# A change to a kernel

A Trainium2 kernel in Tile for eight cores. Each change is traced through the code before it is run; then its result is given, and at the end why.

## The inputs

From the reference program:

~~~python
kernel_name = 'mk_conv_seq_d2_conv_nchw64_dc40f8'
~~~

The reference program's inputs, by name, type and shape, before any split over the cores:

~~~text
x: bfloat16 [4, 64, 80, 80]
L0_conv_mask: bfloat16 [1, 1, 80, 80]
L1_conv_mask: bfloat16 [1, 1, 80, 80]
~~~

## The kernel

This version passes the check below.

~~~python
import numpy as np
import ml_dtypes
import concourse.bass as bass
import concourse.tile as tile
from concourse import mybir
from concourse.libnrt import PhysicalAddress, get_dma_mask_from_physical, logical_to_physical_core_id
from concourse.kernels.custom_comms.operand import DstId, remote_transfer
BF = mybir.dt.bfloat16
F32 = mybir.dt.float32
ACTF = mybir.ActivationFunctionType
ALU = mybir.AluOpType
AX = mybir.AxisListType
ET = mybir.EngineType
PSUM = bass.MemoryType.PSUM
W = 41
M0 = 42
FL = 1888
NT = 13
SC = 10.0
ESC = 1e-4
GRP = [list(range(8))]
CH = [(0, 7), (7, 14)]
SEGS = [[(0, 6), (6, 11)], [(0, 7), (7, 11)]]
XO = M0 + 42
def input_shard_spec():
    return {"x": ("core_a", None, None, None)}
def _tables():
    offs = [dy * W + dx for dy in (-1, 0, 1) for dx in (-1, 0, 1)]
    band = np.zeros((3, 128, 128), np.float32)
    for k in (-1, 0, 1):
        for m in range(128):
            for d in offs:
                r = m + d - 128 * k
                if 0 <= r < 128:
                    band[k + 1, r, m] = 1.0
    valid = np.zeros((128, 14), np.float32)
    for t in range(14):
        for p in range(128):
            y, x = divmod(128 * t + p, W)
            valid[p, t] = 0.0 if (y < 40 and x < 40) else -30000.0
    tri = np.zeros((128, 40), np.float32)
    for k in (-1, 0, 1):
        for m in range(40):
            if 0 <= m + k < 40:
                tri[m + k, m] = 1.0
    flags = np.zeros((8, 128, 1), np.float32)
    flags[3::4] = -30000.0
    return band, valid, flags, tri
def _route(arm, peers, per):
    ps = arm.pa.phys
    base = arm.logical - arm.logical % 8
    taken, res = 0, []
    for r in peers:
        pd = logical_to_physical_core_id(base + r, arm.node_id_4, trn_type="TRN2")
        free = get_dma_mask_from_physical(ps, pd) & ~taken
        mine = [e for e in range(16) if free >> e & 1][:per]
        assert len(mine) == per, (ps, pd, per)
        m = sum(1 << e for e in mine)
        taken |= m
        res.append((PhysicalAddress.from_phys(pd), m))
    return res
def _engines(arm, src, dst):
    base = arm.logical - arm.logical % 8
    a = logical_to_physical_core_id(base + src, arm.node_id_4, trn_type="TRN2")
    b = logical_to_physical_core_id(base + dst, arm.node_id_4, trn_type="TRN2")
    return bin(get_dma_mask_from_physical(a, b)).count("1")
def kernel(tc, ins, outs):
    nc = tc.nc
    x = ins["x"]
    out = outs[0]
    band_np, valid_np, flags_np, tri_np = _tables()
    d_id = nc.inline_tensor(np.eye(128).astype(ml_dtypes.bfloat16))
    d_cst = nc.inline_tensor(np.concatenate([valid_np, band_np[0], band_np[1], band_np[2], tri_np], axis=1).astype(np.float32))
    d_flag = nc.inline_tensor(flags_np.reshape(8 * 128, 1))
    pid = nc.partition_id()
    q = pid % 4
    with tc.tile_pool(name="const", bufs=1) as cp, \
         tc.tile_pool(name="img", bufs=1) as ip, \
         tc.tile_pool(name="small", bufs=2) as sp, tc.tile_pool(name="slow", bufs=1) as slp, \
         tc.tile_pool(name="pg", bufs=3, space=PSUM) as pg, \
         tc.tile_pool(name="po", bufs=1, space=PSUM) as po, \
         tc.tile_pool(name="pm", bufs=2, space=PSUM) as pm, \
         tc.manual_schedule():
        def rows41(ap, r0, n):
            return ap[:, M0 + W * r0: M0 + W * (r0 + n)].rearrange("p (a b) -> p a b", b=W)
        XX = ip.tile([128, 80, 80], BF, name="XX")
        YO = [XX, ip.tile([128, 80, 80], BF, name="XX2")]
        nc.sync.dma_start(XX[0:64, 0:40], x[0, :, 0:40, :])
        nc.scalar.dma_start(XX[0:64, 40:80], x[0, :, 40:80, :])
        nc.scalar.preload_act_table_set("natural_log_exp_and_others")
        identB = cp.tile([128, 128], BF, name="identB")
        nc.gpsimd.dma_start(identB[:], d_id[:, :])
        C = cp.tile([128, 438], F32, name="C")
        nc.gpsimd.dma_start(C[:], d_cst[:, :])
        mk = cp.tile([40, 2, 80], BF, name="mk")
        nc.sync.dma_start(mk[:, 0], ins["L0_conv_mask"][0, 0, 0:80:2, :])
        nc.sync.dma_start(mk[:, 1], ins["L1_conv_mask"][0, 0, 0:80:2, :])
        flag = cp.tile([128, 1], F32, name="flag")
        nc.gpsimd.dma_start(flag[:], d_flag[bass.ds(pid * 128, 128), :])
        VB = [C[:, 0:14]]
        tag = [0]
        bandF = [C[:, 14 + 128 * k:142 + 128 * k] for k in range(3)]
        PBs = [[ip.tile([128, FL], BF, name=f"PB{b}{v}") for v in range(2)] for b in range(2)]
        FFs = [ip.tile([128, 2, FL], BF, name=f"FF{b}") for b in range(2)]
        FRs = [ip.tile([128, 2, 1792], BF, name=f"FR{b}") for b in range(2)]
        bTs = [ip.tile([128, 14, 2, 128], BF, name=f"bT{b}") for b in range(2)]
        def segs(nm):
            return [[ip.tile([128, 14, r1 - r0, 42], BF, name=f"{nm}{b}{k}") for k, (r0, r1) in enumerate(SEGS[b])] for b in range(2)]
        As, Bs, Ds = segs("A"), segs("B"), segs("D")
        E_ = ip.tile([128, 14, SEGS[1][1][1] - SEGS[1][1][0], 42], BF, name="E")
        U_ = ip.tile([128, 14, SEGS[1][1][1] - SEGS[1][1][0], 42], BF, name="U")
        EX_ = ip.tile([128, 14, 42], BF, name="EX")
        Rs = [ip.tile([128, 11, 42], BF, name=f"R{b}") for b in range(2)]
        PLs = [ip.tile([128, 2, 451], BF, name=f"PL{b}") for b in range(2)]
        def zero_pb(e, b, v):
            P_ = PBs[b][v]
            e.memset(P_[:, 0:M0 + W], 0.0)
            e.memset(P_[:, M0 + 40 * W:FL], 0.0)
            c = 40 if v == 1 else 0
            e.memset(rows41(P_[:], 1, 39)[:, :, c:c + 1], 0.0)
        def zero_ff(e, b):
            e.memset(FFs[b][64:128, 0, FL - 1:FL], 0.0)
            e.memset(FFs[b][64:128, 1, FL - 41:FL], 0.0)
        zero_pb(nc.vector, 0, 1)
        zero_ff(nc.vector, 0)
        ones32 = cp.tile([128, 32], BF, name="ones32")
        nc.vector.memset(ones32[:], 1.0)
        o32 = cp.tile([128, 128], BF, name="o32")
        nc.vector.memset(o32[:], 0.125)
        zz = cp.tile([128, 480], BF, name="zz")
        nc.vector.memset(zz[:], 0.0)
        tiny = cp.tile([128, 1], F32, name="tiny")
        nc.vector.memset(tiny[:], 1e-20)
        zero_pb(nc.vector, 1, 1)
        zero_ff(nc.vector, 1)
        zero_pb(nc.gpsimd, 0, 0)
        zero_pb(nc.gpsimd, 1, 0)
        def zero_a(b):
            for k in range(2):
                nc.gpsimd.memset(As[b][k][:, :, :, 0:1], 0.0)
                nc.gpsimd.memset(As[b][k][:, :, :, 41:42], 0.0)
        def zero_n(b):
            nc.gpsimd.memset(Rs[b][:], 0.0)
            for k in range(2):
                nc.gpsimd.memset(Bs[b][k][0:41, 0], 0.0)
                nc.gpsimd.memset(Bs[b][k][:, 13], 0.0)
                nc.gpsimd.memset(Ds[b][k][0:1, 0], 0.0)
                for t0, _ in CH:
                    nc.gpsimd.memset(Ds[b][k][:, t0, 0, 0:1], 0.0)
            nc.gpsimd.memset(PLs[b][:], 0.0)
            if b:
                nc.gpsimd.memset(E_[:], 0.0)
                nc.gpsimd.memset(EX_[:], 0.0)
        def dei(eng, b, v, h, r0, n):
            P_ = PBs[b][v]
            eng(rows41(P_[64 * h:64 * h + 64], r0 + h, n)[:, :, (1 - v):(1 - v) + 40], XX[64 * b:64 * b + 64, 2 * r0 + h:2 * (r0 + n):2, (1 - v):80:2])
        xs = [None, None]
        nsl = [0]
        Zps = [None, None]
        def PF(b, dqs, early, ff0=nc.vector.tensor_copy):
            FF, FR, PB, bT = FFs[b], FRs[b], PBs[b], bTs[b]
            f = PB[1][0:64]
            dqs[0].dma_start(FF[64:128, 0, 0:FL - 1], PB[1][0:64, 1:FL])
            dqs[1].dma_start(FF[64:128, 1, 0:FL - W], PB[1][0:64, W:FL])
            dqs[2].dma_start(FR[0:64, 0, bass.ds(q * 410, 451)], PB[1][0:64, bass.ds(q * 410 + XO, 451)])
            if early:
                nc.gpsimd.tensor_copy(FF[0:64, 1], f)
            else:
                dqs[2].dma_start(FF[0:64, 1], f)
                dqs[2].dma_start(FR[0:64, 1], f[:, XO:XO + 1792])
            C2 = sp.tile([128, 16], F32, name="C2")
            nc.vector.memset(C2[:], 0.0)
            sq = sp.tile([128, 14, 64], F32, name="sq", bufs=1)
            pts = []
            for h in range(2):
                pt = pm.tile([128, 8, 128], BF, name="pt", tag="pm")
                pts.append(pt)
                lo, hi = 7 * h, 7 * h + 7
                for t in range(lo, hi):
                    nc.tensor.transpose(pt[:, t - lo, 0:64], PB[1][0:64, M0 + 128 * t:M0 + 128 * t + 128], identB[0:64, 0:64])
                nc.scalar.activation(sq[:, lo:hi], pt[:, 0:7, 0:64], ACTF.Square)
                if h == 1 and early:
                    nc.vector.tensor_copy(FF[0:64, 0], f)
                yield
            for h in range(2):
                lo, hi = 7 * h, 7 * h + 7
                nc.vector.reduce_sum(C2[:, 1 + lo:1 + hi], sq[:, lo:hi], axis=AX.X)
                nc.scalar.copy(bT[:, lo:hi, 1, 0:64], pts[h][:, 0:7, 0:64])
                yield
            pn = pm.tile([128, 512], F32, name="pn", tag="pm")
            for k in range(3):
                nc.tensor.matmul(pn[:, 0:14], bandF[k], C2[:, k:k + 14], start=(k == 0), stop=(k == 2))
            yield
            n2 = sp.tile([128, 14], F32, name="n2")
            nc.vector.tensor_scalar(n2[:], pn[:, 0:14], ESC * ESC, None, op0=ALU.max)
            y0 = sp.tile([128, 14], F32, name="y0")
            nc.scalar.activation(y0[:], n2[:], ACTF.Ln)
            nc.scalar.activation(y0[:], y0[:], ACTF.Exp, scale=-0.5)
            if early:
                nc.scalar.copy(FR[0:64, 1], f[:, XO:XO + 1792])
            else:
                ff0(FF[0:64, 0], f)
            yield
            ta = sp.tile([128, 14], F32, name="ta")
            nc.vector.scalar_tensor_tensor(ta[:], n2[:], -0.5, y0[:], op0=ALU.mult, op1=ALU.mult)
            nc.vector.tensor_tensor(ta[:], ta[:], y0[:], op=ALU.mult)
            nc.vector.scalar_tensor_tensor(y0[:], ta[:], 1.5, y0[:], op0=ALU.add, op1=ALU.mult)
            yield
            xn = sp.tile([128, 14], F32, name="xn")
            nc.vector.tensor_tensor(xn[:], n2[:], y0[:], op=ALU.mult)
            nsl[0] += 1
            sl = cp.tile([128, 14], F32, name=f"sl{nsl[0]}")
            xhl = sp.tile([128, 3, 2, 14], BF, name="xhl")
            nc.vector.tensor_copy(xhl[:, 1:3, 0], xn[:].unsqueeze(1).broadcast_to([128, 2, 14]))
            nc.vector.tensor_scalar(xhl[:, 0:3:2, 1], xn[:].unsqueeze(1).broadcast_to([128, 2, 14]), -1.0, None, op0=ALU.mult)
            nc.vector.tensor_tensor(xhl[:, 0, 0], xn[:], xhl[:, 1, 0], op=ALU.subtract)
            nc.vector.tensor_tensor(xhl[:, 1, 1], xhl[:, 1, 0], xn[:], op=ALU.subtract)
            nc.vector.tensor_scalar(sl[:], y0[:], SC, None, op0=ALU.mult)
            xs[b] = sl
            yield
            xp = pm.tile([84, 1024], BF, name="xp", tag="pm")
            nc.tensor.transpose(xp[:, 0:128], xhl[:].rearrange("p a b c -> p (a b c)"), identB[:])
            xr = sp.tile([84, 128], BF, name="xr")
            nc.vector.tensor_copy(xr[:], xp[:, 0:128])
            dqs[3].dma_start(FR[64:67].rearrange("r i (t f) -> r (i t) f", f=128), xr[:])
        def PR(b):
            PB, bT = PBs[b], bTs[b]
            for v in (1, 0):
                p0 = 64 if v else 0
                for h in range(2):
                    pt = pm.tile([128, 8, 128], BF, name="pt", tag="pm")
                    lo, hi = 7 * h, 7 * h + 7
                    for t in range(lo, hi):
                        nc.tensor.transpose(pt[:, t - lo, p0:128], PB[v][p0:128, M0 + 128 * t:M0 + 128 * t + 128], identB[p0:128, p0:128])
                    nc.scalar.copy(bT[:, lo:hi, v, p0:128], pt[:, 0:7, p0:128])
                    yield
        def zsum(b, s_, t0, t1):
            r0, r1 = SEGS[b][s_]
            n = 40 * (r1 - r0)
            for t in range(t0, t1):
                gq = t % 4
                nc.tensor.matmul(Zps[b][32 * gq:32 * gq + 32, 0:n].rearrange("p (a b) -> p a b", b=40), ones32[:], As[b][s_][:, t, :, 1:41], start=(t < 4), stop=(t >= 9), skip_group_check=True)
        def G(b, s_, pre=0):
            FF, FR, A = FFs[b], FRs[b], As[b][s_]
            r0, r1 = SEGS[b][s_]
            nr = r1 - r0
            def mv(i, off):
                a = FF[:, i, bass.ds(q * 410 + (M0 + off + W * r0), W * nr)]
                return a.rearrange("p (a b) -> p a b", b=W)[:, :, 0:40]
            Ps = {}
            def head(t):
                P = pg.tile([128, 512], F32, name="P")
                Pv = P[:, 0:40 * nr].rearrange("p (a b) -> p a b", b=40)
                for i, dy in enumerate((-1, 0, 1)):
                    off = dy * W - 1
                    nc.tensor.matmul(Pv, FF[:, 0, M0 + 128 * t + off:M0 + 128 * t + off + 128], mv(0, off), start=(i == 0), stop=False)
                off = -W + 1
                nc.tensor.matmul(Pv, FF[:, 1, M0 + 128 * t + off:M0 + 128 * t + off + 128], mv(1, off), start=False, stop=False)
                Ps[t] = Pv
            for t in range(pre):
                head(t)
                yield
            for t in range(NT):
                if t >= pre:
                    head(t)
                yield
                Pv = Ps.pop(t)
                nc.tensor.matmul(Pv, FR[0:67, 1, 128 * t:128 * t + 128], FR[0:67, 0, bass.ds(q * 410 + W * r0, W * nr)].rearrange("p (a b) -> p a b", b=W)[:, :, 0:40], start=False, stop=True)
                nc.scalar.activation(A[:, t, :, 1:41], Pv, ACTF.Exp, bias=VB[0][:, t:t + 1], scale=xs[b][:, t:t + 1])
                if t == 6:
                    Zps[b] = pg.tile([128, 512], F32, name="Zp", tag="z", bufs=1)
                if t in (6, 10):
                    zsum(b, s_, t - 6, t - 2)
                yield
        def N(b, s_, yq, wq, mq=None, ez=None):
            A, B, D, R = As[b][s_], Bs[b][s_], Ds[b][s_], Rs[b]
            mq = mq or nc.sync
            r0, r1 = SEGS[b][s_]
            nr = r1 - r0
            w = 20 * nr
            zsum(b, s_, 8, 13)
            nc.gpsimd.memset(A[:, 13], 0.0)
            yield
            Zh = sp.tile([128, 2 * w], BF, name=f"Zh{s_}")
            if ez is None:
                nc.scalar.copy(Zh[:], Zps[b][:, 0:2 * w])
            else:
                nc.vector.tensor_tensor(Zh[:], Zps[b][:, 0:2 * w], ez[:, 40 * r0:40 * r1], op=ALU.add)
            yield
            ZR = pm.tile([128, 512], F32, name="ZR", tag="pm")
            nc.tensor.matmul(ZR[:, 0:2 * w], o32[:], Zh[:], start=True, stop=True)
            yield
            Lz = sp.tile([128, 2 * w], F32, name=f"Lz{s_}")
            nc.scalar.activation(Lz[:], ZR[:, 0:2 * w], ACTF.Ln, bias=tiny[:])
            m = 2 * w - (40 if r1 == 11 else 0)
            nc.scalar.activation(R[:, r0:r0 + m // 40, 1:41], Lz[:, 0:m].rearrange("p (a b) -> p a b", b=40), ACTF.Exp, scale=-1.0)
            if r1 == 11:
                nc.scalar.activation(R[:, 10, 1:41], Lz[:, m:], ACTF.Exp, scale=-1.0, bias=flag[:])
            yield
            F = 42 * nr
            Af = A[:].rearrange("p t a b -> p (t a b)")
            Bf = B[:].rearrange("p t a b -> p (t a b)")
            Df = D[:].rearrange("p t a b -> p (t a b)")
            A3, B3, D3 = (z[:].rearrange("p t a b -> p t (a b)") for z in (A, B, D))
            Rf = R[:, r0:r1].rearrange("p a b -> p (a b)")
            for (t0, t1) in CH:
                t1 = min(t1, 13)
                nc.vector.tensor_tensor(A3[:, t0:t1], A3[:, t0:t1], Rf.unsqueeze(1).broadcast_to([128, t1 - t0, F]), op=ALU.mult)
                mq.dma_start(Bf[41:128, t0 * F:t1 * F], Af[0:87, t0 * F:t1 * F])
                yq.dma_start(Bf[0:41, (t0 + 1) * F:(t1 + 1) * F], Af[87:128, t0 * F:t1 * F])
                yield
            for (t0, t1) in CH:
                nc.vector.tensor_tensor(A3[:, t0:t1, 42:F], A3[:, t0:t1, 42:F], B3[:, t0:t1, 0:F - 42], op=ALU.add)
                if s_:
                    nc.vector.tensor_tensor(A[:, t0:t1, 0], A[:, t0:t1, 0], Bs[b][s_ - 1][:, t0:t1, SEGS[b][s_ - 1][1] - SEGS[b][s_ - 1][0] - 1], op=ALU.add)
                mq.dma_start(Df[1:128, t0 * F + 1:t1 * F], Af[0:127, t0 * F:t1 * F - 1])
                u1 = min(t1, 13)
                wq.dma_start(Df[0:1, (t0 + 1) * F + 1:(u1 + 1) * F], Af[127:128, t0 * F:u1 * F - 1])
                yield
            for (t0, t1) in CH:
                nc.vector.tensor_tensor(A[:, t0:t1, :, 1:42], A[:, t0:t1, :, 1:42], D[:, t0:t1, :, 1:42], op=ALU.add)
                yield
        def N1(b, s_, yq, wq):
            A, B, D = As[b][s_], Bs[b][s_], Ds[b][s_]
            r0, r1 = SEGS[b][s_]
            F = 42 * (r1 - r0)
            g = N(b, s_, None, None)
            for _ in range(3):
                next(g)
                yield
            Bl = Bs[b][s_ - 1]
            nl = Bl.shape[2] - 1
            nc.gpsimd.memset(D[:, 13], 0.0)
            next(g)
            nc.scalar.dma_start(EX_[1:128, :, 1:42], Bl[0:127, :, nl, 0:41])
            nc.gpsimd.dma_start(EX_[0:1, 1:14, 1:42], Bl[127:128, 0:13, nl, 0:41])
            yield
            Af, Bf, Df, Ef = (z[:].rearrange("p t a b -> p (t a b)") for z in (A, B, D, E_))
            A3 = A[:].rearrange("p t a b -> p t (a b)")
            Rf = Rs[b][:, r0:r1].rearrange("p a b -> p (a b)")
            for (t0, t1) in CH:
                t1 = min(t1, 13)
                nc.vector.tensor_tensor(A3[:, t0:t1], A3[:, t0:t1], Rf.unsqueeze(1).broadcast_to([128, t1 - t0, F]), op=ALU.mult)
                nc.sync.dma_start(Bf[41:128, t0 * F:t1 * F], Af[0:87, t0 * F:t1 * F])
                nc.gpsimd.dma_start(Bf[0:41, (t0 + 1) * F:(t1 + 1) * F], Af[87:128, t0 * F:t1 * F])
                nc.scalar.dma_start(Ef[42:128, t0 * F + 1:t1 * F], Af[0:86, t0 * F:t1 * F - 1])
                nc.gpsimd.dma_start(Ef[0:42, (t0 + 1) * F + 1:(t1 + 1) * F], Af[86:128, t0 * F:t1 * F - 1])
                nc.sync.dma_start(Df[1:128, t0 * F + 1:t1 * F], Af[0:127, t0 * F:t1 * F - 1])
                nc.scalar.dma_start(Df[0:1, (t0 + 1) * F + 1:(t1 + 1) * F], Af[127:128, t0 * F:t1 * F - 1])
                yield
            for (t0, t1) in CH:
                nc.vector.tensor_tensor(U_[:, t0:t1, 0], A[:, t0:t1, 0], Bl[:, t0:t1, nl], op=ALU.add)
                nc.vector.tensor_tensor(U_[:, t0:t1, 1:], A[:, t0:t1, 1:], B[:, t0:t1, 0:r1 - r0 - 1], op=ALU.add)
                yield
                nc.vector.tensor_tensor(D[:, t0:t1, 0, 1:42], D[:, t0:t1, 0, 1:42], EX_[:, t0:t1, 1:42], op=ALU.add)
                nc.vector.tensor_tensor(D[:, t0:t1, 1:, 1:42], D[:, t0:t1, 1:, 1:42], E_[:, t0:t1, 0:r1 - r0 - 1, 1:42], op=ALU.add)
                if t0 == 0:
                    nc.vector.tensor_tensor(U_[:, t0:t1, :, 1:42], U_[:, t0:t1, :, 1:42], D[:, t0:t1, :, 1:42], op=ALU.add)
                yield
        def GM1(b, s_, O):
            bT = bTs[b]
            r0, r1 = SEGS[b][s_]
            for i, (t0, t1) in enumerate(CH):
                for k, T in enumerate((U_, Ds[b][s_]) if i else (U_,)):
                    for t in range(t0, t1):
                        K = 128 if t < 13 else 17
                        for v in (0, 1):
                            nc.tensor.matmul(O[v][:, W * r0:W * r1].rearrange("p (a b) -> p a b", b=W), bT[0:K, t, v, :], T[0:K, t, :, 1:42], start=(t == 0 and k == 0), stop=(t == 13 and k == 1))
                    yield
        def GM(b, s_, O, vs):
            bT, A = bTs[b], As[b][s_]
            r0, r1 = SEGS[b][s_]
            for t in range(14):
                K = 128 if t < 13 else 17
                for v in vs:
                    nc.tensor.matmul(O[v][:, W * r0:W * r1].rearrange("p (a b) -> p a b", b=W), bT[0:K, t, v, :], A[0:K, t, :, 1:42], start=(t == 0), stop=(t == 13))
                yield
        def newO():
            return [po.tile([128, 512], F32, name=f"O{v}") for v in range(2)]
        def pl_copy(b, O, PL, v, s_, p0, p1, eng):
            c = 1 - v
            r0, r1 = SEGS[b][s_]
            src = O[v][p0:p1, W * r0:W * r1].rearrange("p (a b) -> p a b", b=W)[:, :, c:c + 40]
            dst = PL[p0:p1, v, W * r0:W * r1].rearrange("p (a b) -> p a b", b=W)[:, :, c:c + 40]
            if eng is nc.vector:
                eng.tensor_copy(dst, src)
            else:
                eng.copy(dst, src)
        def EX(b):
            PL, PB = PLs[b], PBs[b]
            O = newO()
            with tc.collective(replica_groups=GRP, shared_outs=[PB[0][:], PB[1][:]], sems=3, stream=("x", b, tag[0])) as cc:
                def send(k, s_, parts):
                    r0, r1 = SEGS[b][s_]
                    per = 4 // len(parts)
                    for arm in tc.SwitchCoreId([ET.Pool], n=512):
                        rank = arm.logical % 8
                        g, qq = rank // 4, rank % 4
                        rt = _route(arm, [4 * g + i for i in range(4)] * len(parts), per)
                        tr = []
                        for i, (v, h) in enumerate(parts):
                            j0 = max(r0, 1 if (h or qq) else 0)
                            j1 = min(r1, 10 if (qq == 3 and not h) else 11)
                            n = W * (j1 - j0)
                            o = M0 + W * (10 * qq + j0)
                            for pa, m in rt[4 * i:4 * i + 4]:
                                tr.append(remote_transfer(dst_ids=[DstId(rid=pa.rid, pnc=pa.pnc)], dma_engine_mask=m, remote_sem=cc.sems[k].sem, src=PL[64 * h:64 * h + 64, v, W * j0:W * j1], dst=PB[v][64 * h:64 * h + 64, o:o + n]))
                        cc.remote_dma_fused(tr)
                    return 4 * len(parts) * per
                yield
                yield from GM(b, 0, O, (1, 0))
                pl_copy(b, O, PL, 1, 0, 0, 128, nc.scalar)
                pl_copy(b, O, PL, 0, 0, 0, 128, nc.vector)
                n0 = send(0, 0, [(1, 0), (1, 1), (0, 0), (0, 1)])
                yield
                yield from GM(b, 1, O, (1,))
                pl_copy(b, O, PL, 1, 1, 0, 64, nc.scalar)
                n1 = send(1, 1, [(1, 0)])
                yield
                yield from GM(b, 1, O, (0,))
                pl_copy(b, O, PL, 1, 1, 64, 128, nc.vector)
                pl_copy(b, O, PL, 0, 1, 0, 128, nc.scalar)
                cc.wait_inc(cc.sems[0], n0, acquire=[PB[v][64 * h:64 * h + 64] for v, h in [(1, 0), (1, 1), (0, 0), (0, 1)]])
                cc.wait_inc(cc.sems[1], n1, acquire=[PB[1][0:64]])
                n2 = send(2, 1, [(1, 1), (0, 0), (0, 1)])
                yield
                cc.wait_inc(cc.sems[2], n2, acquire=[PB[v][64 * h:64 * h + 64] for v, h in [(1, 1), (0, 0), (0, 1)]])
                yield
        fcs = []
        def FC():
            with tc.collective(replica_groups=GRP, shared_outs=[YO[0][:], YO[1][:]], sems=4, stream=("f", tag[0])) as cc:
                fcs.append(cc)
                yield
            yield
        def FIN(b, gm1):
            O = newO()
            Y = sp.tile([64, 22, 80], BF, name="Y")
            OUT = YO[b][:].rearrange("p a c -> p (a c)")
            def ycopy(s_, O, es):
                r0, r1 = SEGS[b][s_]
                for v in range(2):
                    for h in range(2):
                        src = O[v][64 * h:64 * h + 64, W * r0:W * r1].rearrange("p (a b) -> p a b", b=W)[:, :, (1 - v):(1 - v) + 40]
                        es[v](Y[:, 2 * r0 + (1 - h):2 * r1:2, (1 - v):80:2], src)
            vc, ac = nc.vector.tensor_copy, nc.scalar.copy
            cc = fcs[-1]
            def send(s_):
                r0, r1 = SEGS[b][s_]
                for arm in tc.SwitchCoreId([ET.Pool], n=512):
                    rank = arm.logical % 8
                    g, qq = rank // 4, rank % 4
                    ((pa, m),) = _route(arm, [0], _engines(arm, rank, 0))
                    lo = max(2 * r0, 1 if qq == 0 else 2)
                    hi = min(2 * r1, 21 if qq == 3 else 22)
                    y0 = 20 * qq - 1 + lo
                    cc.remote_dma_fused([remote_transfer(dst_ids=[DstId(rid=pa.rid, pnc=pa.pnc)], dma_engine_mask=m, remote_sem=cc.sems[2 * b + s_].sem, src=Y[:].rearrange("p a b -> p (a b)")[:, lo * 80:hi * 80], dst=OUT[64 * g:64 * g + 64, y0 * 80:(y0 + hi - lo) * 80])])
            def cuts(z, s_):
                e = 2 * SEGS[b][0][1]
                if s_ == 0:
                    return [z.rearrange("p (q r) -> p q r", q=4)[:, :, 80:(e - 1) * 80], z[:, 0:80]]
                o = (e - 1) * 80
                return [z[:, o:o + 4800].rearrange("p (q r) -> p q r", q=3)[:, :, 0:(22 - e) * 80], z[:, o + 4800:]]
            def wait(s_):
                for arm in tc.SwitchCoreId([ET.Pool], n=512):
                    if arm.logical % 8 == 0:
                        cc.wait_inc(cc.sems[2 * b + s_], sum(_engines(arm, r, 0) for r in range(8)), acquire=cuts(OUT, s_))
            yield
            yield from GM(b, 0, O, (0, 1))
            ycopy(0, O, (ac, ac) if b else (vc, ac))
            send(0)
            yield
            O2 = [pg.tile([128, 512], F32, name="P") for _ in range(2)] if b else O
            yield from gm1(b, O2)
            ycopy(1, O2, (vc, ac) if b else (vc, vc))
            send(1)
            yield
            wait(0)
            store(b, 0, [nc.sync, nc.sync])
            wait(1)
            store(b, 1, [nc.sync, nc.sync])
            yield
        stored = {}
        def put_out(b, s_, g, eng, dst, src):
            ins_ = eng.dma_start(dst, src).ins
            if s_ == 0:
                stored.setdefault((b, g), []).append(ins_)
            else:
                for o_ in stored[b, g]:
                    tc.declare_no_dep(ins_, o_, reason="the two stores write different rows")
        def store(b, s_, engs):
            if s_ == 0:
                for g in range(2):
                    stored[b, g] = []
            e = 2 * SEGS[b][0][1]
            for g in range(2):
                src = YO[b][64 * g:64 * g + 64].rearrange("p a c -> p (a c)")
                dst = out[2 * g + b].rearrange("c a e -> c (a e)")
                if s_ == 0:
                    def cut(z):
                        return z.rearrange("p (q r) -> p q r", q=4)[:, :, 80:(e - 1) * 80]
                    put_out(b, s_, g, engs[g], cut(dst), cut(src))
                    put_out(b, s_, g, engs[g], dst[:, 0:80], src[:, 0:80])
                else:
                    o = (e - 1) * 80
                    def cut(z):
                        return z[:, o:o + 4800].rearrange("p (q r) -> p q r", q=3)[:, :, 0:(22 - e) * 80]
                    put_out(b, s_, g, engs[g], cut(dst), cut(src))
                    put_out(b, s_, g, engs[g], dst[:, o + 4800:], src[:, o + 4800:])
        def drain(g):
            for _ in g:
                pass
        def step(g, n=1):
            for _ in range(n):
                if next(g, 0) == 0:
                    return
        def weave(main, plan):
            i = 0
            for _ in main:
                for fn in plan.get(i, ()):
                    fn()
                i += 1
            for k in sorted(plan):
                if k >= i:
                    for fn in plan[k]:
                        fn()
        def adv(g, n=1):
            return lambda: step(g, n)
        nc.sync.dma_start(XX[64:128], x[1])
        dei(nc.vector.tensor_copy, 0, 1, 0, 0, 20)
        dei(nc.vector.tensor_copy, 0, 1, 0, 20, 20)
        mf = cp.tile([40, 2, 42], F32, name="mf")
        nc.gpsimd.memset(mf[:], 0.0)
        mb = cp.tile([40, 2, 40], F32, name="mb")
        ne = cp.tile([40, 2, 40], F32, name="ne")
        cnt = cp.tile([40, 2], F32, name="cnt")
        nm = cp.tile([128, 2], F32, name="nm")
        any_ = cp.tile([1, 1], F32, name="any")
        fl = cp.tile([1, 1], mybir.dt.int32, name="fl")
        ones_f = cp.tile([40, 128], F32, name="ones_f")
        nc.gpsimd.memset(ones_f[:], 1.0)
        def mask_a():
            nc.vector.tensor_copy(mf[:, :, 1:41], mk[:, :, 0:80:2])
            nc.vector.tensor_tensor(mb[:], mf[:, :, 0:40], mf[:, :, 1:41], op=ALU.add)
            nc.vector.tensor_tensor(mb[:], mb[:], mf[:, :, 2:42], op=ALU.add)
        def mask_s():
            ms = pg.tile([128, 512], F32, name="P")
            nc.tensor.matmul(ms[0:40, 0:80], C[0:40, 398:438], mb[:].rearrange("p a b -> p (a b)"), start=True, stop=True)
            return ms
        def mask_b(ms):
            nc.vector.tensor_scalar(ne[:].rearrange("p a b -> p (a b)"), ms[0:40, 0:80], 0.0, None, op0=ALU.not_equal)
            nc.vector.reduce_sum(cnt[:], ne[:], axis=AX.X)
        def mask_c():
            mn = pg.tile([128, 512], F32, name="P")
            nc.tensor.matmul(mn[:, 0:2], ones_f[:], cnt[:], start=True, stop=True)
            return mn
        def mask_d(mn):
            nc.vector.tensor_copy(nm[:], mn[:, 0:2])
            nc.vector.tensor_tensor(any_[:], nm[0:1, 0:1], nm[0:1, 1:2], op=ALU.add)
            nc.vector.tensor_scalar(fl[:], any_[:], 1.0, None, op0=ALU.min)
        pf0 = PF(0, [nc.sync, nc.sync, nc.sync, nc.sync], True)
        pf1 = PF(1, [nc.sync, nc.sync, nc.gpsimd, nc.sync], False)
        pr0 = PR(0)
        pr1 = PR(1)
        g00 = G(0, 0, 3)
        def warm(n):
            Q = pg.tile([128, 512], F32, name="P")
            for _ in range(n):
                nc.tensor.matmul(Q[:, 0:480], o32[:], zz[:], start=True, stop=True)
        mask_a()
        step(pf0, 2)
        ms = mask_s()
        step(pf0, 2)
        mask_b(ms)
        step(pf0)
        mn = mask_c()
        dei(nc.vector.tensor_copy, 1, 1, 0, 0, 40)
        step(pf0, 1)
        mask_d(mn)
        step(pf0, 1)
        drain(pf0)
        zero_a(0)
        zero_n(0)
        zero_a(1)
        zero_n(1)
        xs0 = xs[0]
        rv = nc.values_load(fl[0:1, 0:1], min_val=0, max_val=1)
        with tc.If(rv == 0) as cmp:
            NSTEP = [3, 4, 6, 7, 9, 12, 25, 28, 42, 45]
            def put(p, base, steps, fn):
                for o in steps:
                    p.setdefault(base + o, []).append(fn)
            def stream(segs, p):
                i = 0
                for gen in segs:
                    for _ in gen:
                        for fn in p.pop(i, ()):
                            fn()
                        i += 1
                for k in sorted(p):
                    for fn in p.pop(k):
                        fn()
            def chain(*gs):
                for g in gs:
                    yield from g
            def layer(b0_extra, b1_extra, nxt):
                pass
            S = nc.sync
            P_ = nc.gpsimd
            n00, n01 = N(0, 0, S, P_), N(0, 1, S, P_)
            n10, n11 = N(1, 0, S, S), N(1, 1, P_, S)
            ex0 = EX(0)
            step(g00, 3)
            p = {}
            put(p, 1, [0], lambda: dei(nc.vector.tensor_copy, 0, 1, 1, 0, 40))
            put(p, 4, [0], lambda: dei(nc.vector.tensor_copy, 0, 0, 0, 0, 40))
            put(p, 7, [0], lambda: dei(nc.vector.tensor_copy, 0, 0, 1, 0, 40))
            for k, (v, h) in enumerate([(1, 1), (0, 0), (0, 1)]):
                put(p, 12 + k, [0], lambda v=v, h=h: dei(nc.gpsimd.tensor_copy, 1, v, h, 0, 40))
            put(p, 10, [0, 2, 5, 7, 10, 13, 16, 18, 22], adv(pf1))
            put(p, 34, [0, 3, 6, 9], adv(pr0))
            put(p, 56, [0, 4, 8, 12], adv(pr1))
            put(p, 26, NSTEP, adv(n00))
            put(p, 52, NSTEP, adv(n01))
            put(p, 78, NSTEP, adv(n10))
            put(p, 74, range(16), adv(ex0))
            put(p, 40, [0], lambda: nc.gpsimd.memset(YO[1][:], 0.0))
            stream([g00, G(0, 1), G(1, 0), G(1, 1)], {k: v for k, v in p.items() if k < 104})
            drain(n01)
            pf0 = PF(0, [nc.sync, nc.sync, nc.gpsimd, nc.sync], False, nc.scalar.copy)
            ex1 = EX(1)
            step(n11, 2)
            step(ex0, 2)
            step(n11)
            step(ex0, 3)
            step(n10)
            step(ex0, 4)
            step(n11)
            step(ex0, 6)
            step(n11, 2)
            step(ex0, 15)
            step(pf0, 2)
            drain(ex0)
            step(pf0, 2)
            step(n10)
            step(pf0)
            step(ex1, 5)
            step(pf0)
            drain(n10)
            step(pf0)
            step(ex1, 4)
            step(pf0)
            step(n11)
            g00 = G(0, 0, 3)
            step(g00)
            drain(pf0)
            step(n11)
            step(g00, 2)
            step(ex1, 7)
            pf1 = PF(1, [nc.sync, nc.sync, nc.gpsimd, nc.sync], False)
            pr0 = PR(0)
            pr1 = PR(1)
            p = {}
            put(p, 0, [1, 2], adv(n11))
            put(p, 5, [0], adv(ex1, 15))
            put(p, 7, [0], adv(ex1, 17))
            put(p, 12, [0, 1, 2, 3, 5, 8, 10, 12, 14], adv(pf1))
            put(p, 28, [0, 2, 4, 6], adv(pr0))
            n00, n01 = N(0, 0, S, P_), N(0, 1, S, P_)
            n10, n11 = N(1, 0, S, P_), N1(1, 1, None, None)
            put(p, 26, NSTEP, adv(n00))
            put(p, 52, NSTEP, adv(n01))
            put(p, 78, NSTEP, adv(n10))
            put(p, 59, [0, 4, 8, 12], adv(pr1))
            f0 = FIN(0, lambda b, O: GM(b, 1, O, (0, 1)))
            fc = FC()
            put(p, 74, [0], adv(fc))
            put(p, 74, range(16), adv(f0))
            stream([g00, G(0, 1), G(1, 0), G(1, 1)], {k: v for k, v in p.items() if k < 104})
            drain(n01)
            drain(pr1)
            step(n11, 2)
            step(f0, 2)
            step(n11)
            step(f0, 3)
            step(n10)
            step(n11)
            step(f0, 9)
            step(n11, 2)
            step(f0)
            warm(9)
            drain(f0)
            drain(n10)
            f1 = FIN(1, lambda b, O: GM1(b, 1, O))
            step(n11, 4)
            step(f1, 16)
            drain(n11)
            drain(f1)
            drain(fc)
        with cmp.Else():
            tag[0] = 1
            xs[0] = xs0
            dmm = nc.dram_tensor("mm_rows", [2 * 1792], F32)
            padrow = slp.tile([1, 152], F32, name="padrow")
            nc.vector.memset(padrow[:], 0.0)
            mm = slp.tile([40, 2, 41], F32, name="mm")
            nc.vector.memset(mm[:], 0.0)
            nc.vector.tensor_scalar(mm[:, :, 0:40], ne[:], -1.0, 1.0, op0=ALU.mult, op1=ALU.add)
            identF = slp.tile([128, 128], F32, name="identF")
            nc.vector.tensor_copy(identF[:], identB[:])
            wm = slp.tile([128, 128], BF, name="wm")
            nc.vector.memset(wm[0:64], 0.0)
            nc.vector.memset(wm[64:128], -10.0)
            mms, vbs, pbs = [], [], []
            for k in range(2):
                row = dmm[1792 * k:1792 * k + 1792]
                nc.sync.dma_start(row[1640:1792].rearrange("(o f) -> o f", o=1), padrow[:])
                nc.sync.dma_start(row[0:1640].rearrange("(y x) -> y x", x=41), mm[:, k])
                mrow = slp.tile([14, 128], F32, name="mrow")
                nc.sync.dma_start(mrow[:], row.rearrange("(t f) -> t f", f=128))
                mp = pm.tile([128, 512], F32, name="mp", tag="pm")
                nc.tensor.matmul(mp[:, 0:14], mrow[:], identF[0:14, 0:14], start=True, stop=True)
                mcol = cp.tile([128, 14], F32, name=f"mcol{k}")
                nc.vector.tensor_copy(mcol[:], mp[:, 0:14])
                vb = cp.tile([128, 14], F32, name=f"vb{k}")
                nc.vector.tensor_scalar(vb[:], mcol[:], 30000.0, -30000.0, op0=ALU.mult, op1=ALU.add)
                mms.append(mcol)
                vbs.append(vb)
            def SM(b, k):
                FF, FR = FFs[b], FRs[b]
                slm = slp.tile([128, 14], F32, name="slm")
                nc.vector.tensor_tensor(slm[:], xs[b][:], mms[k][:], op=ALU.mult)
                run = slp.tile([128, 440], F32, name="run")
                nc.vector.memset(run[:], -30000.0)
                def mv(i, off):
                    a = FF[:, i, bass.ds(q * 410 + (M0 + off), W * 11)]
                    return a.rearrange("p (a b) -> p a b", b=W)[:, :, 0:40]
                for t in range(NT):
                    P = pg.tile([128, 512], F32, name="P")
                    Pv = P[:, 0:440].rearrange("p (a b) -> p a b", b=40)
                    for i, dy in enumerate((-1, 0, 1)):
                        off = dy * W - 1
                        nc.tensor.matmul(Pv, FF[:, 0, M0 + 128 * t + off:M0 + 128 * t + off + 128], mv(0, off), start=(i == 0), stop=False)
                    off = -W + 1
                    nc.tensor.matmul(Pv, FF[:, 1, M0 + 128 * t + off:M0 + 128 * t + off + 128], mv(1, off), start=False, stop=True)
                    ts = slp.tile([128, 440], F32, name="ts")
                    nc.vector.tensor_scalar(ts[:], P[:, 0:440], slm[:, t:t + 1], C[:, t:t + 1], op0=ALU.mult, op1=ALU.add)
                    nc.vector.tensor_tensor(run[:], run[:], ts[:], op=ALU.max)
                mx = slp.tile([40, 11], F32, name="mx")
                for j in range(11):
                    tp = pm.tile([128, 512], F32, name="tp", tag="pm")
                    nc.tensor.matmul(tp[0:40, 0:128], run[:, 40 * j:40 * j + 40], identF[:], start=True, stop=True)
                    nc.vector.reduce_max(mx[:, j:j + 1], tp[0:40, 0:128], axis=AX.X)
                nc.vector.tensor_scalar(mx[:], mx[:], 0.1, None, op0=ALU.mult)
                hl = slp.tile([40, 3, 11], BF, name="hl")
                nc.vector.tensor_copy(hl[:, 1:3], mx[:].unsqueeze(1).broadcast_to([40, 2, 11]))
                nc.vector.tensor_tensor(hl[:, 0], mx[:], hl[:, 1], op=ALU.subtract)
                hp = pm.tile([33, 1024], BF, name="hp", tag="pm")
                nc.tensor.transpose(hp[:, 0:40], hl[:].rearrange("p a b -> p (a b)"), identB[0:40, 0:40])
                hr = slp.tile([33, 41], BF, name="hr")
                nc.vector.memset(hr[:], 0.0)
                nc.vector.tensor_copy(hr[:, 0:40], hp[:, 0:40])
                nc.sync.dma_start(FR[64:67, 0, bass.ds(q * 410, 451)].rearrange("r (j c) -> r j c", c=41), hr[:])
                ep = pm.tile([128, 512], F32, name="ep", tag="pm")
                nc.tensor.matmul(ep[:, 0:440].rearrange("p (a b) -> p a b", b=40), wm[0:66, :], FR[0:66, 0, bass.ds(q * 410, 451)].rearrange("p (a b) -> p a b", b=W)[:, :, 0:40], start=True, stop=True)
                ez = slp.tile([128, 440], F32, name="ez")
                nc.scalar.activation(ez[:], ep[:, 0:440], ACTF.Exp)
                nc.vector.tensor_scalar(ez[:], ez[:], nm[:, k:k + 1], 0.25, op0=ALU.mult, op1=ALU.mult)
                return ez
            for v, h in ((1, 1), (0, 0), (0, 1)):
                for b in range(2):
                    dei(nc.vector.tensor_copy, b, v, h, 0, 40)
            nc.gpsimd.memset(YO[1][:], 0.0)
            fc = FC()
            for k in range(2):
                VB[0] = vbs[k][:]
                if k:
                    step(fc)
                for b in range(2):
                    if k or b:
                        drain(PF(b, [nc.sync] * 4, False))
                    drain(PR(b))
                    ez = SM(b, k)
                    for s_ in range(2):
                        drain(G(b, s_))
                        drain(N(b, s_, nc.sync, nc.sync, None, ez))
                for b in range(2):
                    drain(FIN(b, lambda b, O: GM(b, 1, O, (0, 1))) if k else EX(b))
            drain(fc)
~~~

## The check

Each version is built for the chip and then run in the instruction-level simulator with its race detector on. The run must end, and the outputs must be finite and agree with the reference within bounds. A version can fail by a data race, a semaphore race, a deadlock, NaN or inf, wrong values, a read of memory that it has not written, or a refusal by the build. The simulator fills memory that was never written with NaN and refuses most reads of bytes that still belong to an earlier tile. Tile gives a tile its slot at its first write; tiles of one tag take their slots in the order in which the code first writes them, while other ready work may be reordered; a deadlock over slots is found when the kernel is built. The race detector takes semaphore waits and drains, with what follows from them, as order. Queue order serves between TensorE's matmuls and transposes, except in the row-tile case below; on another engine it does not order a compute instruction's write after an earlier compute instruction's read, whatever the distance. It also counts as data races, when nothing orders them, two engines on one PSUM bank and 32-partition quadrant, reads included; two matmuls from different row tiles of one tiling mode into one bank and quadrant; and two Pool instructions in which different Q7 cores both read or both write the same 16 partitions, the cores being counted from each operand's start partition. A wait on an engine's compute instruction covers its earlier compute instructions. Most reads of SBUF or PSUM bytes last written under another tensor's name are refused, padding included.

## Change 1, to the kernel above

~~~diff
--- before.py
+++ after.py
@@ -476,6 +476,7 @@
             yield
             wait(0)
             store(b, 0, [nc.sync, nc.sync])
+            yield
             wait(1)
             store(b, 1, [nc.sync, nc.sync])
             yield
@@ -585,7 +586,7 @@
         xs0 = xs[0]
         rv = nc.values_load(fl[0:1, 0:1], min_val=0, max_val=1)
         with tc.If(rv == 0) as cmp:
-            NSTEP = [3, 4, 6, 7, 9, 12, 25, 28, 42, 45]
+            NFAST = [3, 4, 6, 7, 9, 12, 25, 28, 31, 34]
             def put(p, base, steps, fn):
                 for o in steps:
                     p.setdefault(base + o, []).append(fn)
@@ -619,75 +620,64 @@
             put(p, 10, [0, 2, 5, 7, 10, 13, 16, 18, 22], adv(pf1))
             put(p, 34, [0, 3, 6, 9], adv(pr0))
             put(p, 56, [0, 4, 8, 12], adv(pr1))
-            put(p, 26, NSTEP, adv(n00))
-            put(p, 52, NSTEP, adv(n01))
-            put(p, 78, NSTEP, adv(n10))
-            put(p, 74, range(16), adv(ex0))
+            put(p, 26, NFAST, adv(n00))
+            put(p, 52, NFAST, adv(n01))
+            put(p, 78, [3, 4, 6, 7, 9, 12, 22, 25], adv(n10))
+            put(p, 60, [0], adv(ex0))
+            put(p, 62, range(14), adv(ex0))
+            put(p, 76, [0], adv(ex0))
+            put(p, 82, [0], adv(ex0, 15))
+            put(p, 83, range(7), adv(ex0, 2))
+            put(p, 90, [0], adv(ex0))
             put(p, 40, [0], lambda: nc.gpsimd.memset(YO[1][:], 0.0))
+            pf0 = PF(0, [nc.sync, nc.sync, nc.gpsimd, nc.sync], False, nc.scalar.copy)
+            put(p, 92, [0, 1, 3, 4, 7, 9, 11], adv(pf0))
             stream([g00, G(0, 1), G(1, 0), G(1, 1)], {k: v for k, v in p.items() if k < 104})
             drain(n01)
-            pf0 = PF(0, [nc.sync, nc.sync, nc.gpsimd, nc.sync], False, nc.scalar.copy)
             ex1 = EX(1)
             step(n11, 2)
-            step(ex0, 2)
-            step(n11)
-            step(ex0, 3)
-            step(n10)
-            step(ex0, 4)
-            step(n11)
-            step(ex0, 6)
-            step(n11, 2)
-            step(ex0, 15)
-            step(pf0, 2)
-            drain(ex0)
-            step(pf0, 2)
-            step(n10)
-            step(pf0)
-            step(ex1, 5)
-            step(pf0)
-            drain(n10)
-            step(pf0)
-            step(ex1, 4)
             step(pf0)
             step(n11)
             g00 = G(0, 0, 3)
             step(g00)
+            step(n11)
             drain(pf0)
-            step(n11)
+            step(n11, 2)
+            drain(ex0)
             step(g00, 2)
-            step(ex1, 7)
+            step(ex1)
             pf1 = PF(1, [nc.sync, nc.sync, nc.gpsimd, nc.sync], False)
             pr0 = PR(0)
             pr1 = PR(1)
             p = {}
-            put(p, 0, [1, 2], adv(n11))
-            put(p, 5, [0], adv(ex1, 15))
-            put(p, 7, [0], adv(ex1, 17))
-            put(p, 12, [0, 1, 2, 3, 5, 8, 10, 12, 14], adv(pf1))
-            put(p, 28, [0, 2, 4, 6], adv(pr0))
+            put(p, 0, [1, 3], adv(n10))
+            put(p, 5, range(7), adv(ex1, 2))
+            put(p, 12, [0], adv(ex1))
+            put(p, 6, [0, 3, 11, 14], adv(n11))
+            put(p, 22, [0], adv(ex1, 15))
+            put(p, 23, range(7), adv(ex1, 2))
+            put(p, 30, [0, 10, 11], adv(ex1))
+            put(p, 31, [0, 1, 3, 4, 7, 10, 12, 14, 16], adv(pf1))
+            put(p, 50, [0, 2, 4, 6], adv(pr0))
             n00, n01 = N(0, 0, S, P_), N(0, 1, S, P_)
             n10, n11 = N(1, 0, S, P_), N1(1, 1, None, None)
-            put(p, 26, NSTEP, adv(n00))
-            put(p, 52, NSTEP, adv(n01))
-            put(p, 78, NSTEP, adv(n10))
-            put(p, 59, [0, 4, 8, 12], adv(pr1))
+            put(p, 26, NFAST, adv(n00))
+            put(p, 52, NFAST, adv(n01))
+            put(p, 78, [3, 4, 6, 7, 9, 12, 22, 25], adv(n10))
+            put(p, 61, [0, 4, 8, 12], adv(pr1))
             f0 = FIN(0, lambda b, O: GM(b, 1, O, (0, 1)))
             fc = FC()
-            put(p, 74, [0], adv(fc))
-            put(p, 74, range(16), adv(f0))
+            put(p, 60, [0], adv(fc))
+            put(p, 60, [0], adv(f0))
+            put(p, 62, range(15), adv(f0))
+            put(p, 80, range(15), adv(f0))
+            put(p, 96, [0], adv(f0))
             stream([g00, G(0, 1), G(1, 0), G(1, 1)], {k: v for k, v in p.items() if k < 104})
             drain(n01)
             drain(pr1)
+            step(n11, 3)
+            step(n11)
             step(n11, 2)
-            step(f0, 2)
-            step(n11)
-            step(f0, 3)
-            step(n10)
-            step(n11)
-            step(f0, 9)
-            step(n11, 2)
-            step(f0)
-            warm(9)
             drain(f0)
             drain(n10)
             f1 = FIN(1, lambda b, O: GM1(b, 1, O))
~~~

### Trace

1. The diff, in order.
   - FIN gains a `yield` between `store(b, 0, ...)` and `wait(1)`. It touches `cc.sems[2 * b + s_]` and YO.
   - `NSTEP` becomes `NFAST`, whose last two offsets are 31 and 34 instead of 42 and 45. It drives n00 and n01, in both layers.
   - Layer 1: n10 has eight offsets. ex0 moves into the stream at 60, 62–75, 76, 82 (15 steps), 83–89 (two each) and 90. pf0 is created before the stream and runs from 92. These touch As, Ds, bTs, PBs, PSUM tags O0/O1 and `pm`.
   - Between the streams: the woven n11/ex0/pf0/ex1 steps are shortened.
   - Layer 2: n10's rest at 1, 3. ex1 at 5–12, 22–30, 40, 41. n11 at 6, 9, 17, 20. pf1 at 31–47. pr0 at 50, pr1 at 61. fc and f0 at 60, 62–76, 80–94, 96.
   - The tail drops `warm(9)` and the f0 interleaving.

2. Index arithmetic. Each `G` yields twice per t, 26 times in all. g00's three pre-heads are consumed before each stream. The segments therefore occupy indices 0–25, 26–51, 52–77 and 78–103. Entries at one index run in the order of their `put` calls.

3. Steps of `N`: 1 is zsum; 2 is Zh; 3 writes `ZR` (tag `pm`); 4 reads it for Lz; 5 and 6 scale A and send B; 7 and 8 add B and send D; 9 and 10 add D into A.
   Steps of `EX`: 1 opens the collective; 2–15 are GM of segment 0; 16 copies and sends; 17–30 are GM v=1 of segment 1; 31 sends; 32–45 are GM v=0; 46 waits for sems 0 and 1 and sends; 47 waits for sem 2; 48 ends.

4. Does GM of ex0 segment 0 read finished A? n00 at base 26 runs at 29, 30, 32, 33, 35, 38, 51, 54, 57, 60, so step 10 is at 60. GM begins at 62. Closed by `put(p, 62, range(14), adv(ex0))`.

5. Does GM of segment 1 read finished A? n01 at base 52 runs at 55, 56, 58, 59, 61, 64, 77, 80, 83, 86. The D additions are at 83 and 86. `put(p, 82, [0], adv(ex0, 15))` runs steps 17–31, the whole v=1 GM, its copy and send 1. All 14 trips read `A[0:K, t, :, 1:42]` before `nc.vector.tensor_tensor(A[:, t0:t1, :, 1:42], ..., D...)` is written in the code. Tile orders the later add after these reads, so there is no race. The products lack the D share, about half of each fold. This gives wrong values, if the kernel builds and the `rv == 0` branch runs. The old code called `drain(n01)` before step 17.

6. The same place in layer 2: f0 step 17 is at 80 and takes t = 0, with t = 1 and 2 at 81 and 82. n01's first D addition is at 83. At 83 itself n01 was put before f0, so t = 3 is right. The first three trips lack D.

7. Does pf0 at 92 read received data? ex0 counts 1 at 60, 15 after 75, 16 at 76, 31 at 82, 45 at 89 and 46 at 90. Step 46 holds `cc.wait_inc(cc.sems[1], n1, acquire=[PB[1][0:64]])`. PF reads only `PB[1][0:64]`. The bT rewrite at 95 follows GM's last read at 89. This holds.

8. PSUM tag `pm` has `bufs=2`, so first writes and last uses need care. `PF` writes pt0 in step 1 and pt1 in step 2. pt0's last read is the `nc.scalar.copy(bT[:, lo:hi, 1, 0:64], pts[h]...)` of step 3, and pt1's is in step 4. Between steps 2 and 3 both slots are held.
   - Layer 1, pf0 at 92, 93, 95, 96: n10's ZR is at 84 and read at 85. No other `pm` tile falls in 92–95.
   - Between the streams: pf0's pn was read at 101. n11's ZR is written, then read by its next step, and xp follows in `drain(pf0)`. Two slots suffice.

9. Layer 2, pf1: `put(p, 31, [0, 1, 3, 4, 7, 10, 12, 14, 16], adv(pf1))` gives 31, 32, 34, 35, 38, 41, 43, 45, 47. n00 has 29, 30, 32, 33. The code order is then:
   - 31: transposes into pt0 (slot one), Square.
   - 32: pf1 was put first, so pt1 (slot two); then n00 step 3, `ZR = pm.tile(...)` with its matmul.
   - 33: n00 step 4, `nc.scalar.activation(Lz[:], ZR...)`.
   - 34: pf1 step 3, the copy that ends pt0.
   ZR is a third live `pm` tile. Its matmul waits for pt0's release, and pt0's release waits for the ScalarE copy. On ScalarE that copy stands after Lz, which waits for ZR. The Trainium skill's PSUM page says ScalarE queues are strict FIFO. In code order this is a cycle.

10. Could reordering break the cycle? The copy depends only on pt0 and on bT readers already past (ex1's GM ended at 29). A scheduler free to hoist it would escape. The kernel is under `tc.manual_schedule()`, which reads as keeping the written order, though its body is not printed. The old layer 2 had pf1 at 12, 13, 14, 15, with pn read at 20 and xp at 26. ZR came at 32, so no third tile was ever live.

11. Other places.
   - ex1 in layer 2: n10 ends at 3 and GM begins at 5. n11 has six steps before the stream and four more by 20, with segment 1 at 22. In order.
   - O0/O1: ex1's last read is at 30 and f0's first write at 62.
   - `adv(n10)` and `adv(n11)` bind the old generators before the names are reassigned.
   - The new yield in FIN only moves `wait(1)` to the later `drain(f0)`. Both semaphores stay separate by `2 * b + s_`.
   - `warm` wrote a scratch P tile only.

12. Weighing. Two faults are found: the three-tile hold on `pm` at layer 2 indices 31–34, and GM reading A before its D addition. The first is met at the build if the written order is kept. The second is met only once the kernel runs, and would decide if the builder hoists the copy. The forecast is a slot deadlock found by the build, with wrong values as the alternative.

Verdict before the run: it deadlocks (chance of passing: 3 in 100).

### Result

The version deadlocked.

~~~text
concourse.bass_interp.DeadlockException: Deadlock detected!
Tile ZR_4411 (needed by I-4412, InstMatmult from kernel.py::291) is waiting for a slot of tag 'pm' of pool 'pm' (bufs=2); all of that tag's slots are held by pt_4388, pt_4402.
If the tiles on a line above must be live at the same time, raise bufs= for their tag or give some of them another tag.
Core 0, ins I-4413, InstMatmult from kernel.py::268 deadlocked waiting for instruction I-4412, InstMatmult from kernel.py::291 to start in instruction I-4413
Core 0, ins I-4414, InstActivation from kernel.py::269 deadlocked waiting for instruction I-4413, InstMatmult from kernel.py::268 to complete in instruction I-4414
Core 0, ins I-4416, InstActivation from kernel.py::294 deadlocked waiting for instruction I-4412, InstMatmult from kernel.py::291 to complete in instruction I-4416
Core 0, ins I-4416, InstActivation from kernel.py::294 deadlocked waiting for instruction I-4414, InstActivation from kernel.py::269 to start in instruction I-4416
Core 0, ins I-4417, InstActivation from kernel.py::296 deadlocked waiting for instruction I-4416, InstActivation from kernel.py::294 to complete in instruction I-4417
Core 0, ins I-4419, InstMatmult from kernel.py::256 deadlocked waiting for instruction I-4413, InstMatmult from kernel.py::268 to start in instruction I-4419
Core 0, ins I-4420, InstMatmult from kernel.py::256 deadlocked waiting for instruction I-4419, InstMatmult from kernel.py::256 to start in instruction I-4420
Core 0, ins I-4421, InstMatmult from kernel.py::256 deadlocked waiting for instruction I-4420, InstMatmult from kernel.py::256 to start in instruction I-4421
Core 0, ins I-4422, InstMatmult from kernel.py::258 deadlocked waiting for instruction I-4421, InstMatmult from kernel.py::256 to start in instruction I-4422
Core 0, ins I-4424, InstTensorCopy from kernel.py::188 deadlocked waiting for instruction I-4417, Ins
~~~

## Trying a fix

Step 9 holds: slots pt_4388 and pt_4402 are pf1's, ZR_4411 is n00's and the third live `pm` tile, and I-4416 (Lz) stands before I-4424, the line 188 copy, where the message is cut. Steps 5 and 6 also hold, so ex0 and f0 need mending.

~~~diff
--- before.py
+++ after.py
@@ -627,6 +627,6 @@
             put(p, 62, range(14), adv(ex0))
             put(p, 76, [0], adv(ex0))
-            put(p, 82, [0], adv(ex0, 15))
-            put(p, 83, range(7), adv(ex0, 2))
+            put(p, 87, [0], adv(ex0, 15))
+            put(p, 88, range(2), adv(ex0, 7))
             put(p, 90, [0], adv(ex0))
             put(p, 40, [0], lambda: nc.gpsimd.memset(YO[1][:], 0.0))
@@ -658,5 +658,5 @@
             put(p, 23, range(7), adv(ex1, 2))
             put(p, 30, [0, 10, 11], adv(ex1))
-            put(p, 31, [0, 1, 3, 4, 7, 10, 12, 14, 16], adv(pf1))
+            put(p, 31, [3, 4, 5, 6, 8, 10, 12, 14, 16], adv(pf1))
             put(p, 50, [0, 2, 4, 6], adv(pr0))
             n00, n01 = N(0, 0, S, P_), N(0, 1, S, P_)
@@ -671,6 +671,6 @@
             put(p, 60, [0], adv(f0))
             put(p, 62, range(15), adv(f0))
-            put(p, 80, range(15), adv(f0))
-            put(p, 96, [0], adv(f0))
+            put(p, 83, range(15), adv(f0))
+            put(p, 98, [0], adv(f0))
             stream([g00, G(0, 1), G(1, 0), G(1, 1)], {k: v for k, v in p.items() if k < 104})
             drain(n01)
~~~

ZR is read at 33 and pt0 starts at 34, so two pm slots suffice; pf1 still ends at 47, before G(1, 0) at 52. ex0 takes segment 1 from 87, after n01's last addition at 86, and still counts 46 at 90. f0 takes t = 0 at 83 behind n01 and t = 7 at 90. The remaining risk is a hidden race or deadlock in the new interleaving; none shows in the recount. Chance of passing: 85 in 100.

The patched version passed the check.

The pass confirms that the patched schedule builds and gives right values; it was not run on a chip. The patch cures both faults and gives up little: pf1 starts three indices later, ex0's segment 1 five and f0's three. No run tested the ex0 and f0 hunks alone, so their need rests on the code. Index by index, pf0, pr0 and pr1, which are re-timed `pm` users too, need no mending.

## Why change 1 failed

The deciding rule comes from the message: a tile waits until a slot of its tag is released, so the read that releases the slot must not itself wait, through data or an in-order queue, for the waiting tile. Here pt0's copy stands behind `Lz`, the reader of `ZR`, on ScalarE. Before the change pf1 ran from 12 to 26, ahead of `ZR` at 32. For the second fault the rule is that Tile orders a read against the writes in the order of the code, so a read written before an addition gets the old value; before the change ex0's step 17 came after the stream, behind n01's last addition. A deadlock over slots is found when the kernel is built, so nothing reaches a chip.

The trace in hindsight. The forecast was right, and step 9 decided it. Step 10 rested on the body of `tc.manual_schedule()`, which is not printed; the result shows that the copy was not hoisted past the activations.

The second fault, of steps 5 and 6, was never run by itself. By the code it holds: n01's D additions stood at 83 and 86, ex0's `adv(ex0, 15)` at 82 and f0's segment 1 from 80.

To carry over. When interleaved generators that share a PSUM tag are re-timed, list each tile's first write and last read by stream index, and look for a new first write that falls while all the tag's slots await reads issued later. It is safe only if the read that frees its slot does not wait, through data or its queue, for that write. Check also that each consumer step still follows its producer's last step on the same data.
